# A change to a kernel

A Trainium2 kernel in raw Bass. Each change is traced through the code before it is run; then its result is given, and at the end why.

## The inputs

From the reference program:

~~~python
kernel_name = 'mk_adaln_attn_ffn_d1_seqx_r8_4520e3'
~~~

The reference program's inputs, by name, type and shape:

~~~text
x: float32 [16, 128, 128]
cond_1024: float32 [16, 128]
L0_cond_weight: float32 [128, 128]
L0_attn_w_qkv: float32 [192, 128]
L0_attn_w_proj: float32 [128, 128]
L0_attn_q_gain: float32 [16]
L0_cond2_Wx: float32 [128, 512]
L0_cond2_Wh: float32 [128, 512]
L0_cond2_b: float32 [512]
L0_ffn_clip_x: float32 [1]
L0_ffn_clip_down: float32 [1]
L0_ffn_w_gate: float32 [352, 128]
L0_ffn_w_up: float32 [352, 128]
L0_ffn_w_down: float32 [128, 352]
~~~

## The kernel

This version passes the check below. Parts that the changes do not touch are left out, as marked.

~~~python
from contextlib import ExitStack
import numpy as np
import concourse.bass as bass
from concourse import mybir
ALU = mybir.AluOpType
ACT = mybir.ActivationFunctionType
AX = mybir.AxisListType
F32 = mybir.dt.float32
# ... lines 9 to 15 stand in the diff
MAGIC = 1.5 * 2.0 ** 23
MASKED = -3.0e38
# ... lines 18 to 23 stand in the diff
    S = BLOCKS * ROWS
    HEADS = q_gain.shape[0]
    HD = D // HEADS
    KV = (w_qkv.shape[0] - D) // (2 * HD)
    REP = HEADS // KV
    NQKV = w_qkv.shape[0]
    NH = HEADS + KV
# ... lines 31 to 33 left out
    GATES = Wx.shape[1] // P
    I = w_gate.shape[0]
    IC = -(-I // P)
    I_LAST = I - (IC - 1) * P
    STACK = 32
    assert D == P and S == P and HD == 8 and REP == 4 and KV == 4 and ROWS == 32
    TOK = B * S
    BTOK = B * ROWS
    QUAD = 4 * S
    NQUAD = TOK // QUAD
# ... lines 44 to 46 left out
    BANK_STEPS = 512 // (GATES * B)
    PARTS = 3
    with ExitStack() as ctx:
        def sb(name, shape, dt):
            return ctx.enter_context(nc.sbuf_tensor(name, shape, dt))
        def sem(name):
            return ctx.enter_context(nc.semaphore(name))
        bank = [ctx.enter_context(nc.psum_tensor(f"bank{i}", [P, 512], F32)) for i in range(8)]
# ... lines 55 to 64 left out
        rope_sb = sb("rope_sb", [P, BLOCKS, 2, HD], F32)
# ... lines 66 to 68 left out
        ident_f = sb("ident_f", [P, P], F32)
        ident_h = sb("ident_h", [P, P], F16)
        ident_b = sb("ident_b", [P, P], BF16)
        zero_w = sb("zero_w", [P, P], BF16)
        diag_w = sb("diag_w", [P, (BLOCKS - 1) * ROWS + P], BF16)
        mask_rows = sb("mask_rows", [P, ROWS], BF16)
# ... lines 75 to 80 stand in the diff
        condw_sq = sb("condw_sq", [P, D], F32)
        demod = sb("demod", [P, 3, B], F32)
        mods = sb("mods", [P, 2, BLOCKS, B, ROWS], F32)
        tw = sb("tw", [P, 3, D], BF16)
# ... lines 85 to 95 left out
        sin_part = sb("sin_part", [P, 2, TILES * NH, HD], F32)
# ... lines 97 to 103 left out
        v_0 = sb("v_0", [P, TILES, KV, P], F32)
# ... lines 105 to 116 left out
        x1T = sb("x1T", [P, S, B], F32)
        wh_hi = sb("wh_hi", [P, GATES * P], F16)
        wh_lo = sb("wh_lo", [P, GATES * P], F16)
# ... lines 120 to 122 left out
        h0_f = sb("h0_f", [P, B], F32)
        gates_sb = sb("gates_sb", [P, 2, (GATES + 1) * B], F32)
        prod = sb("prod", [P, 2 * B], F32)
        o_scaled = sb("o_scaled", [P, B], F32)
# ... lines 127 to 133 stand in the diff
        fmax = sb("fmax", [P, 3, 3], F32)
# ... lines 135 to 148 stand in the diff
        hid_max = sb("hid_max", [P, S // BANK_STEPS], F32)
# ... lines 150 to 163 stand in the diff
        def heads_of(t, k):
            return t[:, k % 2, :, :].rearrange("p t (h e) -> p (t h) e", e=HD)
        def head_rows(g):
            return slice(STACK * g, STACK * (g + 1))
        def tile_b(T):
            return slice(TB * T, TB * (T + 1))
        ld_x = [sem(f"ld_x{i}") for i in range(BLOCKS)]
# ... lines 171 to 232 left out
        v_moved = [sem(f"v_moved{i}") for i in range(BLOCKS)]
# ... lines 234 to 250 left out
        x1_ready = sem("x1_ready")
# ... lines 252 to 271 left out
        hidden_hi = sem("hidden_hi")
        hidden_f = sem("hidden_f")
        hidden_lo = sem("hidden_lo")
        hid_maxed = sem("hid_maxed")
        ffn_pads = sem("ffn_pads")
        finv_ready = sem("finv_ready")
        ffn_rounded = sem("ffn_rounded")
        ffn_q = sem("ffn_q")
        fqT_psum = sem("fqT_psum")
# ... lines 281 to 294 stand in the diff
        silu_done = sem("silu_done")
        h_done = sem("h_done")
        hmaxed = sem("hmaxed")
# ... lines 298 to 316 stand in the diff
        def unit(k, u):
            return UNIT_BASE[k] + u
        def per_unit(k):
            return B // UNITS[k]
# ... lines 321 to 427 left out
        def _(sp):
            def move_values(k):
# ... lines 430 to 432 left out
                for c in range(TB):
                    src = v_tok[head_rows(c), :, :, :].rearrange("p t g e -> p t (g e)")
                    if k < 2:
                        for i in range(2):
                            rows = slice(2 * ROWS * i + ROWS * k, 2 * ROWS * i + ROWS * (k + 1))
# ... lines 438 to 457 left out
            for m, w in enumerate((w_gate, w_up)):
                sp.dma_start(ffn_nat[:, m, 0:(IC - 1) * P].rearrange("p (c d) -> p c d", c=IC - 1),
                             w[0:(IC - 1) * P, :].rearrange("(c p) d -> p c d", p=P)).then_inc(ld_ffn, 16)
                sp.dma_start(ffn_nat[0:I_LAST, m, (IC - 1) * P:IC * P], w[(IC - 1) * P:I, :]).then_inc(ld_ffn, 16)
# ... lines 462 to 464 left out
            for n, (c, part) in enumerate(STORES):
                sp.wait_ge(out_ready, n + 1)
                sp.dma_start(outT[:, c * QUAD + part.start:c * QUAD + part.stop], out_sb[:, c, part]).then_inc(stored[n], 16)
# ... lines 468 to 470 left out
        def _(gp):
            G = nc.gpsimd
            made, normed = [0], [0]
            def then(ins):
                made[0] += 1
                ins.then_inc(pool, 1)
                gp.wait_ge(pool, made[0])
            def head_norms(k, tiles):
                c = k % 2
                def then_qk(ins):
                    normed[0] += 1
                    ins.then_inc(qk_pool, 1)
                    gp.wait_ge(qk_pool, normed[0])
                if tiles.start == 0:
                    gp.wait_ge(squares_summed, 2 * k + 2)
                    then_qk(G.tensor_scalar(qk_r[:, c, 1, :], qk_r[:, c, 1, :], 1.0 / HD, FP32_EPS, ALU.mult, ALU.add))
                    gp.wait_ge(rotated, 2 * (k - 1))
                    gp.wait_ge(gain_ready, 1)
                n = tiles.stop - tiles.start
                hs = slice(NH * tiles.start, NH * tiles.stop)
# ... lines 491 to 493 left out
            def row_norms(k):
                gp.wait_ge(y_squares, TILES * (k + 1))
                G.tensor_scalar(rms_y[:, 0, :], y_sum[:, :], 1.0 / D, FP32_EPS, ALU.mult, ALU.add).then_inc(y_link, 1)
                gp.wait_ge(y_link, Y_OPS * k + 1)
                if k > 0:
                    gp.wait_ge(yn_ready, 2 + TILES * (k - 1))
                    gp.wait_ge(yn_ready_v, 2)
                G.tensor_tensor(rms_y[:, 2, :], rms_y[:, 0, :], minus_half[:, :].broadcast_to([P, TILES]), ALU.pow).then_inc(y_link, 1)
            def max_parts(k, u):
                n = unit(k, u)
                bs = slice(per_unit(k) * u, per_unit(k) * (u + 1))
                gp.wait_ge(maxed, KV * (n + 1))
                G.tensor_copy(m_stack[:, bs, :, 3 * HD], neg_max[:, bs, :]).then_inc(max_hi, 1)
                gp.wait_ge(max_hi, n + 1)
                G.tensor_tensor(m_stack[:, bs, :, 3 * HD + 1], neg_max[:, bs, :], m_stack[:, bs, :, 3 * HD],
                                ALU.subtract).then_inc(max_lo, 1)
            def normalise_0(T):
                gp.wait_ge(inverted, T + 1)
# ... lines 512 to 520 left out
            G.memset(v_tok[:, :, :, HD], 1.0).then_inc(v_pads, 1)
            then(G.memset(diag_w[:, :], 0.0))
            gp.wait_ge(demod_eps, 1)
            G.tensor_tensor(demod[:, 0, :], demod[:, 1, :], minus_half[:, :].broadcast_to([P, B]), ALU.pow).then_inc(demod_ready, 1)
# ... lines 525 to 530 left out
            for j in range(REP):
                rows = slice(ROWS * j, ROWS * (j + 1))
                then(G.affine_select(out=mask_rows[rows, :], in_=mask_rows[rows, :], compare_op=ALU.is_ge, fill=MASKED, base=0,
                                     pattern=[[-1, ROWS]], channel_multiplier=1))
                ins = G.affine_select(out=mask_cols[rows, :], in_=mask_cols[rows, :], compare_op=ALU.is_ge, fill=MASKED,
                                      base=0, pattern=[[1, ROWS]], channel_multiplier=-1)
                if j < REP - 1:
                    then(ins)
            ins.then_inc(masks, 1)
            gp.wait_ge(masks, 1)
            then(G.memset(gate_pick[:, :, :], 0.0))
            for part in range(PARTS):
                G.affine_select(out=gate_pick[:, :, :], in_=gate_pick[:, :, :], compare_op=ALU.not_equal, fill=1.0,
                                base=-GATES * part, pattern=[[-1, GATES], [0, B]], channel_multiplier=1).then_inc(masks, 1)
# ... lines 545 to 550 stand in the diff
                gp.wait_ge(ld_x[k], 16)
                G.tensor_tensor(mod_x[:, k, :, :], xT_sb[:, k, :, :], ysT[:, :].unsqueeze(2).broadcast_to([P, B, ROWS]),
                                ALU.mult).then_inc(modx_pool, 1)
            gp.wait_ge(ld_bias, 16)
            gp.wait_ge(factor_ready, 1)
            then(G.tensor_tensor(bias_g[:, 0, :], bias_sb[:, :], gate_f[:, GATES:2 * GATES], ALU.mult))
            then(G.tensor_copy(bias_part[:, 0, :], bias_g[:, 0, :]))
            then(G.tensor_tensor(bias_g[:, 1, :], bias_g[:, 0, :], bias_part[:, 0, :], ALU.subtract))
            then(G.tensor_copy(bias_part[:, 1, :], bias_g[:, 1, :]))
            G.tensor_tensor(bias_part[:, 2, :], bias_g[:, 1, :], bias_part[:, 1, :], ALU.subtract).then_inc(bias_ready, 1)
# ... lines 561 to 563 left out
            gp.wait_ge(wh_cast, 1)
            G.tensor_tensor(wh_lo[:, :], wh_sb[:, :], wh_hi[:, :], ALU.subtract).then_inc(wh_split, 1)
            head_norms(2, slice(0, TILES))
# ... lines 567 to 571 left out
            head_norms(3, slice(0, TILES // 2))
            max_parts(2, 2)
            head_norms(3, slice(TILES // 2, TILES))
            max_parts(2, 3)
            row_norms(2)
# ... lines 577 to 588 stand in the diff
            def fill(out, one, filled=pads):
                dims = list(out.shape)
                src = one
                for _ in dims[2:]:
                    src = src.unsqueeze(1)
                A.activation(out, src.broadcast_to(dims), ACT.Copy).then_inc(filled, 1)
            def qkv_out(k, h):
# ... lines 596 to 604 left out
                A.activation(qkv[:, k % 2, 2 * h:2 * h + 2, :], src[:, :, 0:NQK], ACT.Copy).then_inc(qkv_ready, 1)
# ... lines 606 to 608 left out
            def values_out(k, h):
# ... lines 610 to 619 left out
                A.activation(v_tok[:, 2 * h:2 * h + 2, :, 0:HD], src[:, :, NQK:NQKV].rearrange("p t (g e) -> p t g e", e=HD),
                             ACT.Copy).then_inc(v_tok_ready, 1)
            def values_0_spread():
# ... lines 623 to 627 left out
                for i in range(TB):
                    rows = head_rows(i)
                    A.activation(v_0[rows, :, :, STACK * i:STACK * i + HD],
                                 v_tok[rows, :, :, 0:HD], ACT.Copy).then_inc(v0_ready, 1)
# ... lines 632 to 651 left out
            def upper(k, h, part):
                ts = slice(2 * h, 2 * h + 2)
                src = heads_of(rot, k).rearrange("p (t h) e -> p t h e", t=TILES)[:, ts, :, :]
                ks = k_stack[:, k % 2, ts, :, :]
                qs = q_stack[:, k % 2, ts, :, :, :].rearrange("p t j g e -> p t (j g) e")
                if part == 0:
# ... lines 658 to 662 left out
                    A.activation(qs[:, :, :, 0:HD], src[:, :, 0:HEADS, :], ACT.Copy).then_inc(hi_ready, 1)
                else:
                    A.activation(ks[:, :, :, HD:2 * HD], src[:, :, HEADS:, :], ACT.Copy)
                    A.activation(qs[:, :, :, 2 * HD:3 * HD], src[:, :, 0:HEADS, :], ACT.Copy).then_inc(dup_ready, 1)
            def keys_out(k):
# ... lines 668 to 671 left out
                A.activation(kT[:, :, ROWS * k:ROWS * (k + 1)], src, ACT.Copy).then_inc(keysT_ready, 1)
# ... lines 673 to 689 left out
            def exps(k, u, g):
# ... lines 691 to 695 left out
                A.activation(probs[0:keys, n % 2, g, :], bank[COL_BANKS[k][g]][0:keys, :], ACT.Exp,
                             scale=gain_max[0:keys, 2:3]).then_inc(probs_ready, 1)
# ... lines 698 to 727 left out
            A.activation(ident_b[:, :], ident_f[:, :], ACT.Copy).then_inc(casts, 1)
            A.activation(ident_h[:, :], ident_f[:, :], ACT.Copy).then_inc(casts, 1)
# ... lines 730 to 732 left out
            A.activation(twT[:, 0:2, :], bank[2][:, 0:D].bitcast(BF16).rearrange("p (c d) -> p c d", c=2), ACT.Copy).then_inc(ternT_ready, 1)
# ... lines 734 to 759 left out
            scale = ac.alloc_register("gate_scale")
# ... lines 761 to 763 left out
            for part, i in GATE_SCALES:
                A.activation(wh_sb[:, part], wh_sb[:, part], ACT.Copy, scale=gate_f[:, i:i + 1]).then_inc(wh_scaled, 1)
            ac.wait_ge(wh_scaled, 2)
            A.activation(wh_hi[:, :], wh_sb[:, :], ACT.Copy).then_inc(wh_cast, 1)
            A.activation(h0_f[:, :], cond_sb[:, :], ACT.Copy, scale=H_SCALE).then_inc(h0_ready, 1)
# ... lines 769 to 778 left out
            for part, i in GATE_SCALES:
                A.activation(wx_sb[:, part], wx_sb[:, part], ACT.Copy, scale=gate_f[:, 2 + i:3 + i]).then_inc(wx_scaled, 1)
            y_square(0, 3)
            ac.wait_ge(biasT_psum, 1)
            A.activation(twT[:, 2, :], bank[5][:, 3 * P:3 * P + P // 2].bitcast(BF16), ACT.Copy).then_inc(proj_T_ready, 1)
            A.activation(bias_T[:, :], bank[5][0:PARTS * GATES, PAIRS * NV:PAIRS * NV + P // 2].bitcast(BF16),
                         ACT.Copy).then_inc(biasT_ready, 1)
# ... lines 786 to 796 left out
            def side_a(t):
# ... lines 798 to 810 left out
                for k in range(1, BLOCKS):
                    for T in range(TILES):
                        if t == Y_SQUARE_AT[k][T]:
                            y_square(k, T)
                    if t == Y_SCALE_AT[k]:
# ... lines 816 to 821 stand in the diff
                        if t == YT_AT[k][T]:
                            yT_out(k, T)
                    for u in range(UNITS[k]):
# ... lines 825 to 846 left out
                for k in (2, 3):
                    for n, (at, place) in enumerate(trig_of(k)):
# ... lines 849 to 852 left out
                if t == FROUND_AT - 1:
                    ac.wait_ge(ld_clip, 32)
                    A.activation(sig[:, :], clip_sb[:, :], ACT.Exp, scale=-1.0).then_inc(exp_clip, 1)
# ... lines 856 to 866 stand in the diff
                ac.wait_ge(finv_ready, 1)
                A.activation(fq_f[:, m, c * P:(c + 1) * P], ffn_nat[:, m, c * P:(c + 1) * P], ACT.Copy,
                             scale=finv[:, m, c:c + 1], bias=MAGIC).then_inc(ffn_rounded, 1)
            for t in range(S):
                now, nxt = t % 2, (t + 1) % 2
                ac.wait_ge(preact, t + 1)
                slot = (t % BANK_STEPS) * GATES * B
                A.activation(gates_sb[:, now, 0:GATES * B], bank[(t // BANK_STEPS) % 2][:, slot:slot + GATES * B], ACT.Tanh,
                             scale=scale).then_inc(gates_done, 1)
                if t < LAST_SLOT:
                    side_a(t)
                ac.wait_ge(cell, t + 1)
                A.activation(tanh_c[:, :], gates_sb[:, nxt, GATES * B:], ACT.Tanh, scale=0.5).then_inc(tanh_done, 1)
# ... lines 880 to 912 stand in the diff
            emptied = {b0: [] for b0 in range(8)}
            def claim(b0):
                for s, n in emptied[b0]:
                    pe.wait_ge(s, n)
                emptied[b0] = []
            def modulate(k):
# ... lines 919 to 927 left out
                E.matmul(bank[LIN_BANKS[k]][:, :], condw_sb[:, :], mod_x[:, k, :, :], start=True, stop=True).then_inc(lin_ready, 1)
# ... lines 929 to 1031 left out
            def weigh_pairs(u):
# ... lines 1033 to 1038 left out
                for c in range(TB):
                    for g in range(KV):
                        for i in range(2):
                            rows = slice(2 * ROWS * i, 2 * ROWS * (i + 1))
# ... lines 1043 to 1156 left out
            E.transpose(bank[5][:, PAIRS * NV:PAIRS * NV + P // 2].bitcast(BF16)[0:PARTS * GATES, :],
                        bias_part[:, :, :].rearrange("p c g -> p (c g)"), ident_b[:, :]).then_inc(biasT_psum, 1)
# ... lines 1159 to 1170 left out
            pe.wait_ge(modT_ready, BLOCKS)
# ... lines 1172 to 1174 left out
            pe.wait_ge(x1_ready, 1)
# ... lines 1176 to 1180 left out
            def recur(t):
# ... lines 1182 to 1188 left out
                pe.wait_ge(hidden_hi, t)
                products_of(wh_hi, h_hi)
                products_of(wh_lo, h_hi)
                pe.wait_ge(hidden_lo, t)
                products_of(wh_hi, h_lo).then_inc(preact, 1)
                chunk = t // BANK_STEPS + 1
                if chunk < S // BANK_STEPS:
                    if slot == 1:
                        fill_bias(1 - dst)
                    if slot == BANK_STEPS - GATES:
                        pe.wait_ge(x1_ready, x1_needed(chunk))
                    if slot >= BANK_STEPS - GATES:
                        fill_piece(1 - dst, chunk, slot - (BANK_STEPS - GATES))
            def side(t):
# ... lines 1203 to 1242 left out
                for _ in range(FILLER[t]):
                    E.matmul(bank[1 - ((t + 1) // BANK_STEPS) % 2][:, :], zero_w[:, :],
                             ident_b[:, :].unsqueeze(1).broadcast_to([P, 4, P]), start=False, stop=False, skip_group_check=True)
                if t == FQT_AT:
                    pe.wait_ge(ffn_q, 3)
# ... lines 1248 to 1295 stand in the diff
            done = [0]
            def mark(ins):
                done[0] += 1
                ins.then_inc(dve, 1)
            def then(ins):
                mark(ins)
                v.wait_ge(dve, done[0])
            def scale_x(k):
                v.wait_ge(ld_x[k], 16)
                V.tensor_tensor(mod_x[:, k, :, :], xT_sb[:, k, :, :], ysT[:, :].unsqueeze(2).broadcast_to([P, B, ROWS]),
                                ALU.mult).then_inc(modx_ready, 1)
            def modulated(k):
# ... lines 1308 to 1310 left out
                V.tensor_tensor(modT[:, k, :, :], bank[LIN_BANKS[k]][:, :].rearrange("p (b s) -> p b s", b=B),
                                demod[:, 0, :].unsqueeze(2).broadcast_to([P, B, ROWS]), ALU.mult).then_inc(modT_ready, 1)
            def ternary(cs, n):
# ... lines 1314 to 1323 left out
                v.wait_ge(dve, done[0])
# ... lines 1325 to 1340 left out
                elif c0 < 2:
                    V.tensor_tensor(tw[:, cs, :].rearrange(grp, e=GROUP), tr, tb, ALU.add).then_inc(tern_ready, 1)
                else:
                    order = "p (g j e) -> p g j e"
                    V.tensor_tensor(tw[:, 2, :].rearrange("p (j g e) -> p g j e", g=KV, j=REP),
                                    tw_r[:, 2, :].rearrange(order, g=KV, j=REP), tw_b[:, 2, :].rearrange(order, g=KV, j=REP),
                                    ALU.add).then_inc(tern_ready, 1)
# ... lines 1348 to 1357 left out
            def turn_cos_0(h):
# ... lines 1359 to 1364 left out
                V.tensor_tensor(heads_of(rot, 0)[:, n, :], heads_of(qkv, 0)[:, n, :],
                                rope_sb[:, 0, 0, :].unsqueeze(1).broadcast_to([P, n.stop - n.start, HD]), ALU.mult).then_inc(cos_0, 1)
            def turn_sin_0():
                out = sin_part[:, 0, :, rope_H2:]
                V.tensor_tensor(out, heads_of(qkv, 0)[:, :, 0:rope_H2],
                                rope_sb[:, 0, 1, rope_H2:].unsqueeze(1).broadcast_to([P, TILES * NH, rope_H2]), ALU.mult).then_inc(sin_0, 1)
            def sum_squares(k, h):
# ... lines 1372 to 1377 left out
                V.tensor_reduce(qk_r[:, k % 2, 1, n], heads_of(sq, k)[:, n, :], AX.X, ALU.add).then_inc(squares_summed, 1)
            def head_norm(k, n):
                c = k % 2
                x, y, tmp = qk_r[:, c, 1, :], qk_r[:, c, 0, :], qk_r[:, c, 2, :]
                if n == 0:
                    v.wait_ge(squares_summed, 2 * k + 2)
                    V.tensor_scalar(x, x, 1.0 / HD, FP32_EPS, ALU.mult, ALU.add).then_inc(qk_link, 1)
# ... lines 1385 to 1421 left out
            def lower(k, h):
# ... lines 1423 to 1425 left out
                ks = k_stack[:, k % 2, ts, :, :]
# ... lines 1427 to 1550 left out
            V.tensor_tensor(m_stack[:, :, :, 3 * HD + 1], neg_max[:, :, :], m_stack[:, :, :, 3 * HD], ALU.subtract).then_inc(max_lo, 1)
# ... lines 1552 to 1584 left out
            def side(t):
# ... lines 1586 to 1609 left out
                            if t == MUL_AT[k][h]:
                                scale_heads(k, h)
                            if t == LO_AT[k][h]:
                                lower(k, h)
# ... lines 1614 to 1620 stand in the diff
                    else:
                        mark(V.tensor_reduce(fmax[:, 2, 0:1], ffn_nat[:, 2, 0:I], AX.X, ALU.max, apply_absolute_value=True))
                if t == FMAX_AT + 3:
                    v.wait_ge(dve, done[0])
# ... lines 1625 to 1630 stand in the diff
                    mark(V.tensor_scalar(fq_f[:, m, :], fq_f[:, m, :], MAGIC + QMAX, MAGIC - QMAX - 1.0, ALU.min, ALU.max))
                if FQ_AT <= t < FQ_AT + 3:
                    m = t - FQ_AT
                    v.wait_ge(dve, done[0])
                    V.tensor_scalar(fq[:, m, :], fq_f[:, m, :], -MAGIC, None, ALU.add).then_inc(ffn_q, 1)
            for t in range(S):
                now, nxt = t % 2, (t + 1) % 2
                G = gates_sb
                v.wait_ge(gates_done, t + 1)
                V.scalar_tensor_tensor(out=prod[:, :], in0=G[:, now, 0:2 * B], scalar=1.0, in1=G[:, now, 3 * B:5 * B],
                                       op0=ALU.add, op1=ALU.mult).then_inc(products, 1)
                v.wait_ge(products, t + 1)
                V.scalar_tensor_tensor(out=G[:, nxt, 4 * B:5 * B], in0=prod[:, B:2 * B], scalar=0.5, in1=prod[:, 0:B],
                                       op0=ALU.mult, op1=ALU.add).then_inc(cell, 1)
# ... lines 1645 to 1749 stand in the diff
    cos, sin = np.cos(freqs), np.sin(freqs)
    return np.stack([np.concatenate([cos, cos], 1), np.concatenate([sin, -sin], 1)], 1).astype(np.float32)
def kernel(x, cond_1024, L0_cond_weight, L0_attn_w_qkv, L0_attn_w_proj, L0_attn_q_gain, L0_cond2_Wx, L0_cond2_Wh,
           L0_cond2_b, L0_ffn_clip_x, L0_ffn_clip_down, L0_ffn_w_gate, L0_ffn_w_up, L0_ffn_w_down):
    from concourse import bacc
    from concourse.bass_utils import run_bass_kernel_spmd
    B, S, D = x.shape
    heads = L0_attn_q_gain.shape[0]
    blocks, rows = 4, S // 4
    tables = rope_tables(S, D // heads).reshape(blocks, rows, 2, D // heads).transpose(1, 0, 2, 3)
    arrays = {
        "xT": np.transpose(x.reshape(B, blocks, rows, D), (3, 1, 0, 2)), "condT": np.transpose(cond_1024),
# ... lines 1762 to 1765 left out
        "rope": np.tile(tables, (D // rows, 1, 1, 1)),
# ... lines 1767 to 1778 left out
~~~

## The check

Each version is built for the chip and then run in the instruction-level simulator with its race detector on. The run must end, and the outputs must be finite and agree with the reference within bounds. A version can fail by a data race, a semaphore race, a deadlock, NaN or inf, wrong values, a read of memory that it has not written, or a refusal by the build. The simulator fills memory that was never written with NaN and refuses most reads of bytes that still belong to an earlier tile. The race detector takes semaphore waits and drains, with what follows from them, as order. Queue order serves between TensorE's matmuls and transposes, except in the row-tile case below; on another engine it does not order a compute instruction's write after an earlier compute instruction's read, whatever the distance. It also counts as data races, when nothing orders them, two engines on one PSUM bank and 32-partition quadrant, reads included; two matmuls from different row tiles of one tiling mode into one bank and quadrant; and two Pool instructions in which different Q7 cores both read or both write the same 16 partitions, the cores being counted from each operand's start partition. A wait on an engine's compute instruction covers its earlier compute instructions. Most reads of SBUF or PSUM bytes last written under another tensor's name are refused, padding included.

## Change 1, to the kernel above

~~~diff
--- before.py
+++ after.py
@@ -9,7 +9,7 @@
 F16 = mybir.dt.float16
 BF16 = mybir.dt.bfloat16
 I32 = mybir.dt.int32
-I8 = mybir.dt.int8
+U8 = mybir.dt.uint8
 P = 128
 ROPE_BASE = 10000.0
 QMAX = 127.0
@@ -18,6 +18,10 @@
 FP32_EPS = 2.0 ** -23
 H_SCALE = 8192.0
 GATE_ORDER_IFO = 3
+UPPER_BYTE = 0x64
+TWO_UPPER = float(np.array([UPPER_BYTE << 24 | UPPER_BYTE << 8], np.uint32).view(np.float32)[0])
+BYTE_ZERO = 128.0
+F16_ZERO = 1024.0 + BYTE_ZERO
 def adaln_attention_lstm_ffn(nc, xT, condT, cond_w, w_qkv, w_proj, q_gain, Wx, Wh, b, clip_x,
                              clip_down, w_gate, w_up, w_down, rope, outT):
     D, BLOCKS, B, ROWS = xT.shape
@@ -75,6 +79,8 @@
         mask_cols = sb("mask_cols", [P, ROWS], BF16)
         gate_pick = sb("gate_pick", [PARTS * GATES, GATES, B], BF16)
         ones_row = sb("ones_row", [1, P], F32)
+        two_upper = sb("two_upper", [P, 1], F32)
+        minus_zero = sb("minus_zero", [P, 1], F16)
         gate_k = sb("gate_k", [P, 2 * GATES], F32)
         ysT = sb("ysT", [P, B], F32)
         ys_sq = sb("ys_sq", [P, B], F32)
@@ -127,7 +133,7 @@
         tanh_c = sb("tanh_c", [P, B], F32)
         h_hi = sb("h_hi", [P, 2, B], F16)
         h_lo = sb("h_lo", [P, 2, B], F16)
-        hidden = sb("hidden", [P, TOK], F32)
+        hidden = sb("hidden", [P, TOK + 1], F32)
         wmax = sb("wmax", [P, 2], F32)
         wexp = sb("wexp", [P, 4], I32)
         gate_f = sb("gate_f", [P, 2 * GATES], F32)
@@ -135,14 +141,14 @@
         fscale = sb("fscale", [P, 3, 3], F32)
         finv = sb("finv", [P, 3, 3], F32)
         fq_f = sb("fq_f", [P, 3, 3 * P], F32)
-        fq = sb("fq", [P, 3, 3 * P], BF16)
-        fqT = sb("fqT", [P, 3, IC, P], BF16)
+        fq = sb("fq", [P, 3, 3 * P], F16)
+        fqT = sb("fqT", [P, 3, IC, P], F16)
         sig = sb("sig", [P, 2], F32)
         silu_first = sb("silu_first", [P, 2], F32)
         amax = sb("amax", [P, 8], F32)
         xscale = sb("xscale", [P, 8], F32)
         gu_scale = sb("gu_scale", [P, 2, 3], F32)
-        xq = sb("xq", [P, TOK], BF16)
+        xq = sb("xq", [P, TOK], F16)
         silu_g = sb("silu_g", [P, 2, QUAD], F32)
         h_ffn = sb("h_ffn", [P, IC, TOK], F32)
         h_max = sb("h_max", [P, NQUAD * IC], F32)
@@ -150,14 +156,16 @@
         mod_x, modT = mods[:, 0, :, :, :], mods[:, 1, :, :, :]
         kT = h_ffn[:, 0, 0:TOK // 2].bitcast(F16).rearrange("p (b k) -> p b k", b=B)
         qT_all = h_ffn[:, 2, :].bitcast(F16).rearrange("p (c b q) -> p c b q", c=2, b=B)
-        hq = mods[:, :, :, :, :].rearrange("p m k b s -> p (m k b s)")[:, 0:IC * TOK // 2].bitcast(BF16).rearrange(
+        hq = mods[:, :, :, :, :].rearrange("p m k b s -> p (m k b s)")[:, 0:IC * TOK // 2].bitcast(F16).rearrange(
             "p (k t) -> p k t", k=IC)
         xT_flat = xT_sb[:, :, :, :].rearrange("p k b s -> p (k b s)")
         silu_p = xT_flat[:, 0:2 * QUAD].rearrange("p (u t) -> p u t", u=2)
         up_p = xT_flat[:, 2 * QUAD:4 * QUAD].rearrange("p (u t) -> p u t", u=2)
         out_sb = probs[:, 0, :, :]
-        xq_8 = sin_part[:, :, :, :].rearrange("p c h e -> p (c h e)")[:, 0:TOK // 4].bitcast(I8)
-        hq_8 = v_0[:, :, :, :].rearrange("p t g e -> p (t g e)")[:, 0:IC * TOK // 4].bitcast(I8).rearrange("p (k t) -> p k t", k=IC)
+        xq_8 = xq[:, :].bitcast(U8).rearrange("p (t two) -> p t two", two=2)[:, :, 0]
+        hq_pairs = mods[:, :, :, :, :].rearrange("p m k b s -> p (m k b s)")[:, 0:IC * TOK // 2]
+        hq_8 = hq_pairs.bitcast(U8).rearrange("p (k t two) -> p k t two", k=IC, two=2)[:, :, :, 0]
+        xq_pairs = xq[:, :].bitcast(F32)
         rope_H2 = HD // 2
         factor = wexp[:, 3:4].bitcast(F32)
         tw_out = twT[:, 0:2, :].rearrange("p c d -> p (c d)")
@@ -281,14 +289,8 @@
         fqT_ready = sem("fqT_ready")
         exp_clip = sem("exp_clip")
         amax_part = sem("amax_part")
-        amax_row = sem("amax_row")
-        amax_one = sem("amax_one")
         amax_all = sem("amax_all")
         xscales = sem("xscales")
-        xrounded = sem("xrounded")
-        xrounded_v = sem("xrounded_v")
-        hrounded = sem("hrounded")
-        hrounded_v = sem("hrounded_v")
         xq_ready = sem("xq_ready")
         gu_scales = sem("gu_scales")
         gateup = sem("gateup")
@@ -298,19 +300,29 @@
         up_done = sem("up_done")
         h_pool = sem("h_pool")
         hq_ready = sem("hq_ready")
+        hq_ready_v = sem("hq_ready_v")
+        uppers = sem("uppers")
         down_psum = sem("down_psum")
         out_ready = sem("out_ready")
         stored = [sem(f"stored{i}") for i in range(NQUAD + 1)]
         GATE_SCALES = ((slice(0, GATE_ORDER_IFO * P), 0), (slice(GATE_ORDER_IFO * P, GATES * P), 1))
-        ORDER = (IC - 1,) + tuple(range(IC - 1))
-        POOLED = IC - 1
-        X_ON_ACT = (1,)
         ALL_K = slice(0, IC)
-        H_ON_ACT = ((0, slice(0, 1)), (0, slice(1, 2)), (1, ALL_K), (2, ALL_K), (3, slice(0, 1)))
-        H_ON_DVE = ((0, slice(2, 3)), (3, slice(1, 2)), (3, slice(2, 3)))
-        H_ORDER = ((0, slice(2, 3)), (0, slice(0, 1)), (0, slice(1, 2)), (3, slice(1, 3)), (1, ALL_K), (2, ALL_K), (3, slice(0, 1)))
-        H_LAST = {0: 3, 1: 5, 2: 6, 3: 7}
-        STORES = [(c, slice(0, QUAD)) for c in range(NQUAD - 1)] + [(NQUAD - 1, slice(h * QUAD // 2, (h + 1) * QUAD // 2)) for h in range(2)]
+        FFN = ((0, 1, False), (0, 0, False), (0, 2, True), (1, 1, False), (1, 2, True), (1, 0, True),
+               (2, 1, False), (2, 2, True), (2, 0, True), (3, 1, False), (3, 2, True), (3, 0, False))
+        FFN_BANK = (4, 6, 2)
+        def same_kind(n):
+            return sum(FFN[m][2] == FFN[n][2] for m in range(n))
+        def chunk_rows(k):
+            return P if k < IC - 1 else I_LAST
+        H_ON_ACT = ((0, slice(1, 2)), (1, ALL_K), (2, ALL_K))
+        H_ON_DVE = ((0, slice(0, 1)), (0, slice(2, 3)), (3, ALL_K))
+        H_COUNTS = {0: (1, 2), 1: (2, 0), 3: (0, 3), 2: (3, 0)}
+        DOWN_ORDER = (0, 1, 3, 2)
+        ZEROS_SPREAD = ((0, 4), (5, 7))
+        ZEROS_DOWN = (3, 3, 2, 0)
+        STORES = [(c, slice(0, QUAD)) for c in DOWN_ORDER[:-1]] + [(DOWN_ORDER[-1], slice(h * QUAD // 2, (h + 1) * QUAD // 2)) for h in range(2)]
+        UPPERS_AT = tuple(range(116, 124))
+        SIG_AT = 117
         UNITS = (1, 2, 4, 4)
         UNIT_BASE = tuple(sum(UNITS[:k]) for k in range(BLOCKS + 1))
         ABOVE = (4, 2, 1, 1)
@@ -545,6 +557,8 @@
                 gp.wait_ge(masks, 2 + part)
             then(G.memset(ffn_nat[I_LAST:P, 0:2, (IC - 1) * P:IC * P], 1.0))
             then(G.memset(ffn_nat[:, 2, I:IC * P], 1.0))
+            G.memset(two_upper[:, :], TWO_UPPER).then_inc(ffn_pads, 1)
+            G.memset(minus_zero[:, :], -F16_ZERO).then_inc(ffn_pads, 1)
             G.memset(h_max[:, :], 0.0).then_inc(ffn_pads, 1)
             gp.wait_ge(max_lo, 1)
             for k in (2, 3):
@@ -577,12 +591,12 @@
             for u in range(UNITS[3]):
                 max_parts(3, u)
             row_norms(3)
-            for c in range(NQUAD):
-                for i, k in enumerate(ORDER[:POOLED]):
-                    n, rows = c * POOLED + i, (P if k < IC - 1 else I_LAST)
-                    gp.wait_ge(up_done, n + 1)
-                    G.tensor_tensor(h_ffn[0:rows, k, c * QUAD:(c + 1) * QUAD], silu_p[0:rows, n % 2, :],
-                                    up_p[0:rows, n % 2, :], ALU.mult).then_inc(h_pool, 1)
+            for n, (c, k, on_pool) in enumerate(FFN):
+                if on_pool:
+                    m, rows = same_kind(n), chunk_rows(k)
+                    gp.wait_ge(up_done, m + 1)
+                    G.tensor_tensor(h_ffn[0:rows, k, c * QUAD:(c + 1) * QUAD], silu_p[0:rows, m % 2, :],
+                                    up_p[0:rows, m % 2, :], ALU.mult).then_inc(h_pool, 1)
         @block.scalar
         def _(ac):
             A = nc.scalar
@@ -816,6 +830,13 @@
                         y_scale(k, 0)
                 if FROUND_AT <= t < FROUND_AT + 5:
                     round_ffn(2 * (t - FROUND_AT))
+                if t in UPPERS_AT:
+                    n = UPPERS_AT.index(t)
+                    if n == 0:
+                        ac.wait_ge(x1_ready, 2 * BLOCKS)
+                        ac.wait_ge(ffn_pads, 3)
+                    out = xq_pairs[:, n * 512:(n + 1) * 512] if n < 2 else hq_pairs[:, (n - 2) * 512:(n - 1) * 512]
+                    A.activation(out, two_upper[:, :].broadcast_to([P, 512]), ACT.Copy).then_inc(uppers, 1)
             def side_b(t):
                 for k in range(1, BLOCKS):
                     for T in range(TILES):
@@ -856,11 +877,11 @@
                 if t == FQT_AT + 1:
                     ac.wait_ge(fqT_psum, 1)
                     A.activation(fqT[:, 0:2, :, :],
-                                 bank[4][:, 0:2 * IC * P // 2].bitcast(BF16).rearrange("p (m c d) -> p m c d", m=2, c=IC),
+                                 bank[4][:, 0:2 * IC * P // 2].bitcast(F16).rearrange("p (m c d) -> p m c d", m=2, c=IC),
                                  ACT.Copy).then_inc(fqT_ready, 1)
                 if t == FQT_AT + 2:
                     ac.wait_ge(fqT_psum, 2)
-                    A.activation(fqT[:, 2, :, :], bank[7][:, 0:IC * P // 2].bitcast(BF16).rearrange("p (c d) -> p c d", c=IC),
+                    A.activation(fqT[:, 2, :, :], bank[7][:, 0:IC * P // 2].bitcast(F16).rearrange("p (c d) -> p c d", c=IC),
                                  ACT.Copy).then_inc(fqT_ready, 1)
             def round_ffn(n):
                 m, c = n // 3, n % 3
@@ -880,33 +901,24 @@
                 if t < LAST_SLOT:
                     side_b(t)
             A.activation(silu_first[:, :], clip_sb[:, :], ACT.Silu)
-            ac.wait_ge(xscales, 1)
-            for c in X_ON_ACT:
-                tok = slice(c * QUAD, (c + 1) * QUAD)
-                A.activation(xq_8[:, tok], hidden[:, tok], ACT.Copy, scale=xscale[:, 1:2]).then_inc(xrounded, 1)
             ac.wait_ge(gu_scales, 1)
-            for c in range(NQUAD):
-                for i, k in enumerate(ORDER):
-                    n = c * IC + i
-                    ac.wait_ge(gateup, n + 1)
-                    rows = P if k < IC - 1 else I_LAST
-                    if i < POOLED:
-                        m = c * POOLED + i
-                        if m >= 2:
-                            ac.wait_ge(h_pool, m - 1)
-                        A.activation(silu_p[0:rows, m % 2, :], bank[2 + 2 * i][0:rows, :], ACT.Silu,
-                                     scale=gu_scale[0:rows, 0, k:k + 1]).then_inc(silu_done, 1)
-                        A.activation(up_p[0:rows, m % 2, :], bank[3 + 2 * i][0:rows, :], ACT.Copy,
-                                     scale=gu_scale[0:rows, 1, k:k + 1]).then_inc(up_done, 1)
-                    else:
-                        if c >= 2:
-                            ac.wait_ge(h_done, c - 1)
-                        A.activation(silu_g[:, c % 2, :], bank[2 + 2 * i][:, :], ACT.Silu,
-                                     scale=gu_scale[:, 0, k:k + 1]).then_inc(silu_done, 1)
+            for n, (c, k, on_pool) in enumerate(FFN):
+                m, rows = same_kind(n), chunk_rows(k)
+                b0 = FFN_BANK[k]
+                ac.wait_ge(gateup, 2 * n + 1)
+                if m >= 2:
+                    ac.wait_ge(h_pool if on_pool else h_done, m - 1)
+                silu = silu_p if on_pool else silu_g
+                A.activation(silu[0:rows, m % 2, :], bank[b0][0:rows, :], ACT.Silu, scale=gu_scale[0:rows, 0, k:k + 1]).then_inc(silu_done, 1)
+                if on_pool:
+                    ac.wait_ge(gateup, 2 * n + 2)
+                    A.activation(up_p[0:rows, m % 2, :], bank[b0 + 1][0:rows, :], ACT.Copy,
+                                 scale=gu_scale[0:rows, 1, k:k + 1]).then_inc(up_done, 1)
             ac.wait_ge(xscales, 2)
+            ac.wait_ge(uppers, len(UPPERS_AT))
             for c, ks in H_ON_ACT:
                 tok = slice(c * QUAD, (c + 1) * QUAD)
-                A.activation(hq_8[:, ks, tok], h_ffn[:, ks, tok], ACT.Copy, scale=xscale[:, 5:6]).then_inc(hrounded, 1)
+                A.activation(hq_8[:, ks, tok], h_ffn[:, ks, tok], ACT.Copy, scale=xscale[:, 5:6], bias=BYTE_ZERO).then_inc(hq_ready, 1)
         @block.tensor
         def _(pe):
             E = nc.tensor
@@ -1248,48 +1260,72 @@
                     claim(4)
                     for m in range(2):
                         for k in range(IC):
-                            ins = E.transpose(bank[4][:, :].bitcast(BF16)[:, (m * IC + k) * P:(m * IC + k) * P + P],
-                                              fq[:, m, k * P:(k + 1) * P], ident_b[:, :])
+                            ins = E.transpose(bank[4][:, :].bitcast(F16)[:, (m * IC + k) * P:(m * IC + k) * P + P],
+                                              fq[:, m, k * P:(k + 1) * P], ident_h[:, :])
                     ins.then_inc(fqT_psum, 1)
                 if t == FQT_AT + 1:
                     claim(7)
                     for k in range(IC):
-                        ins = E.transpose(bank[7][:, :].bitcast(BF16)[:, k * P:k * P + P], fq[:, 2, k * P:(k + 1) * P],
-                                          ident_b[:, :])
+                        ins = E.transpose(bank[7][:, :].bitcast(F16)[:, k * P:k * P + P], fq[:, 2, k * P:(k + 1) * P],
+                                          ident_h[:, :])
                     ins.then_inc(fqT_psum, 1)
             for t in range(LAST_SLOT):
                 recur(t + 1)
                 side(t)
+            def zeros_tail(b0, n):
+                for _ in range(n):
+                    E.matmul(bank[b0][:, :], zero_w[:, :], ident_b[:, :].unsqueeze(1).broadcast_to([P, 4, P]), start=True, stop=True)
             def spread_max(n):
                 pe.wait_ge(amax_part, n + 1)
-                E.transpose(bank[0][0:1, 0:P], amax[:, 4 * n:4 * n + 1], ident_f[:, :]).then_inc(amax_row, 1)
-                pe.wait_ge(amax_one, n + 1)
-                E.matmul(bank[1][:, 0:1], ones_row[:, :], amax[0:1, 4 * n + 1:4 * n + 2], start=True,
-                         stop=True).then_inc(amax_all, 1)
+                E.transpose(bank[0][:, 0:P], amax[:, 4 * n:4 * n + 1].broadcast_to([P, P]), ident_f[:, :]).then_inc(amax_all, 1)
+            def less_zero(b0, m, k, rows_in, rows_out, start):
+                w = fqT[0:rows_in, 2, k, :] if m == 2 else fqT[:, m, k, 0:rows_out]
+                E.matmul(bank[b0][0:rows_out, :], w, minus_zero[0:rows_in, :].broadcast_to([rows_in, 512]), start=start, stop=False)
+            pe.wait_ge(fqT_ready, 2)
+            pe.wait_ge(ffn_pads, 3)
+            for k in (1, 0, 2):
+                for m in range(2):
+                    less_zero(FFN_BANK[k] + m, m, k, P, chunk_rows(k), True)
             spread_max(0)
-            pe.wait_ge(fqT_ready, 2)
-            for c in range(NQUAD):
-                pe.wait_ge(xq_ready, c + 1)
-                for i, k in enumerate(ORDER):
-                    n, rows = c * IC + i, (P if k < IC - 1 else I_LAST)
+            zeros_tail(1, ZEROS_SPREAD[0][1])
+            for n, (c, k, on_pool) in enumerate(FFN):
+                if c != FFN[max(n - 1, 0)][0] or n == 0:
+                    pe.wait_ge(xq_ready, c + 1)
+                b0, rows = FFN_BANK[k], chunk_rows(k)
+                if c >= 1:
+                    last = [m for m in range(n) if FFN[m][1] == k][-1]
+                for m in range(2):
                     if c >= 1:
-                        pe.wait_ge(silu_done, n - IC + 1)
-                        if i < POOLED:
-                            pe.wait_ge(up_done, (c - 1) * POOLED + i + 1)
+                        if m == 0:
+                            pe.wait_ge(silu_done, last + 1)
                         else:
-                            pe.wait_ge(h_done, c)
-                    for m in range(2):
-                        ins = E.matmul(bank[2 + 2 * i + m][0:rows, :], fqT[:, m, k, 0:rows],
-                                       xq[:, c * QUAD:(c + 1) * QUAD], start=True, stop=True)
-                    ins.then_inc(gateup, 1)
+                            pe.wait_ge(up_done if FFN[last][2] else h_done, same_kind(last) + 1)
+                        less_zero(b0 + m, m, k, P, rows, True)
+                    E.matmul(bank[b0 + m][0:rows, :], fqT[:, m, k, 0:rows], xq[:, c * QUAD:(c + 1) * QUAD],
+                             start=False, stop=True).then_inc(gateup, 1)
+            zeros_tail(1, ZEROS_SPREAD[1][0])
+            pe.wait_ge(silu_done, len(FFN))
+            pe.wait_ge(up_done, sum(f[2] for f in FFN))
+            for c in (0, 1, 2):
+                for k in range(IC):
+                    less_zero(2 + c, 2, k, chunk_rows(k), P, k == 0)
+            pe.wait_ge(h_done, sum(not f[2] for f in FFN))
+            for k in range(IC):
+                less_zero(5, 2, k, chunk_rows(k), P, k == 0)
             spread_max(1)
-            for c in range(NQUAD):
-                pe.wait_ge(hq_ready, H_LAST[c])
+            zeros_tail(1, ZEROS_SPREAD[1][1])
+            for n, c in enumerate(DOWN_ORDER):
+                on_act, on_dve = H_COUNTS[c]
+                if on_act:
+                    pe.wait_ge(hq_ready, on_act)
+                if on_dve:
+                    pe.wait_ge(hq_ready_v, on_dve)
                 for k in range(IC):
-                    rows = P if k < IC - 1 else I_LAST
+                    rows = chunk_rows(k)
                     ins = E.matmul(bank[2 + c][:, :], fqT[0:rows, 2, k, :], hq[0:rows, k, c * QUAD:(c + 1) * QUAD],
-                                   start=(k == 0), stop=(k == IC - 1))
+                                   start=False, stop=(k == IC - 1))
                 ins.then_inc(down_psum, 1)
+                zeros_tail(1, ZEROS_DOWN[n])
         @block.vector
         def _(v):
             V = nc.vector
@@ -1614,7 +1650,7 @@
                 if FMAX_AT <= t < FMAX_AT + 3:
                     m = t - FMAX_AT
                     v.wait_ge(ld_ffn, 80)
-                    v.wait_ge(ffn_pads, 1)
+                    v.wait_ge(ffn_pads, 3)
                     if m < 2:
                         mark(V.tensor_reduce(fmax[:, m, :], ffn_nat[:, m, :].rearrange("p (c d) -> p c d", c=3), AX.X, ALU.max,
                                              apply_absolute_value=True))
@@ -1625,6 +1661,10 @@
                     then(V.tensor_copy(fmax[:, 2, 1:3], fmax[:, 2, 0:1].broadcast_to([P, 2])))
                     then(V.tensor_scalar(fscale[:, :, :], fmax[:, :, :], 1.0 / QMAX, None, ALU.mult))
                     V.reciprocal(finv[:, :, :], fscale[:, :, :]).then_inc(finv_ready, 1)
+                if t == SIG_AT:
+                    v.wait_ge(exp_clip, 1)
+                    then(V.tensor_scalar(sig[:, :], sig[:, :], 1.0, None, ALU.add))
+                    then(V.reciprocal(sig[:, :], sig[:, :]))
                 if FCLIP_AT <= t < FCLIP_AT + 3:
                     m = t - FCLIP_AT
                     v.wait_ge(ffn_rounded, 3 * (m + 1))
@@ -1645,105 +1685,96 @@
                 V.tensor_scalar(o_scaled[:, :], G[:, now, 2 * B:3 * B], 1.0, H_SCALE / 2, ALU.add, ALU.mult).then_inc(o_ready, 1)
                 v.wait_ge(tanh_done, t + 1)
                 v.wait_ge(o_ready, t + 1)
-                V.tensor_tensor(h_hi[:, now, :], o_scaled[:, :], tanh_c[:, :], ALU.mult).then_inc(hidden_hi, 1)
+                if t < S - 1:
+                    V.tensor_tensor(h_hi[:, now, :], o_scaled[:, :], tanh_c[:, :], ALU.mult).then_inc(hidden_hi, 1)
                 hs = hidden[:, t * B:(t + 1) * B]
                 V.tensor_tensor(hs, o_scaled[:, :], tanh_c[:, :], ALU.mult).then_inc(hidden_f, 1)
                 v.wait_ge(hidden_f, t + 1)
-                V.tensor_tensor(h_lo[:, now, :], hs, h_hi[:, now, :], ALU.subtract).then_inc(hidden_lo, 1)
-                if t % BANK_STEPS == BANK_STEPS - 1:
+                if t < S - 1:
+                    V.tensor_tensor(h_lo[:, now, :], hs, h_hi[:, now, :], ALU.subtract).then_inc(hidden_lo, 1)
+                if t % BANK_STEPS == BANK_STEPS - 1 and t < S - 1 or t == S - 2:
                     piece = t // BANK_STEPS
-                    V.tensor_reduce(hid_max[:, piece:piece + 1], hidden[:, piece * BANK_STEPS * B:(piece + 1) * BANK_STEPS * B],
+                    V.tensor_reduce(hid_max[:, piece:piece + 1], hidden[:, piece * BANK_STEPS * B:(t + 1) * B],
                                     AX.X, ALU.max, apply_absolute_value=True).then_inc(hid_maxed, 1)
+                if t == S - 2:
+                    v.wait_ge(hid_maxed, S // BANK_STEPS)
+                    V.tensor_reduce(hidden[:, TOK:TOK + 1], hid_max[:, :], AX.X, ALU.max).then_inc(hid_maxed, 1)
                 if t < LAST_SLOT:
                     side(t)
-            v.wait_ge(hid_maxed, S // BANK_STEPS)
-            def spread_max(n, clip_col):
+            v.wait_ge(hid_maxed, S // BANK_STEPS + 1)
+            V.tensor_reduce(amax[:, 0:1], hidden[:, (S - 1) * B:TOK + 1], AX.X, ALU.max, apply_absolute_value=True).then_inc(amax_part, 1)
+            def spread_max(n):
                 k = 4 * n
-                v.wait_ge(amax_row, n + 1)
-                V.tensor_reduce(amax[0:1, k + 1:k + 2], bank[0][0:1, 0:P], AX.X, ALU.max).then_inc(amax_one, 1)
                 v.wait_ge(amax_all, n + 1)
-                then(V.tensor_scalar(xscale[:, k:k + 1], bank[1][:, 0:1], sig[:, clip_col:clip_col + 1], 1.0 / QMAX, ALU.mult, ALU.mult))
+                then(V.tensor_reduce(amax[:, k + 1:k + 2], bank[0][:, 0:P], AX.X, ALU.max))
+                then(V.tensor_scalar(xscale[:, k:k + 1], amax[:, k + 1:k + 2], sig[:, n:n + 1], 1.0 / QMAX, ALU.mult, ALU.mult))
                 V.reciprocal(xscale[:, k + 1:k + 2], xscale[:, k:k + 1]).then_inc(xscales, 1)
                 v.wait_ge(xscales, n + 1)
-            V.tensor_reduce(amax[:, 0:1], hid_max[:, :], AX.X, ALU.max).then_inc(amax_part, 1)
-            v.wait_ge(exp_clip, 1)
-            then(V.tensor_scalar(sig[:, :], sig[:, :], 1.0, None, ALU.add))
-            then(V.reciprocal(sig[:, :], sig[:, :]))
-            spread_max(0, 0)
-            then(V.tensor_scalar(xscale[:, 0:1], xscale[:, 0:1], 1.0 / H_SCALE, None, ALU.mult))
-            V.tensor_scalar(gu_scale[:, :, :], fscale[:, 0:2, :], xscale[:, 0:1], None, ALU.mult).then_inc(gu_scales, 1)
-            for c in range(NQUAD):
+            def round_x(c):
                 tok = slice(c * QUAD, (c + 1) * QUAD)
-                if c in X_ON_ACT:
-                    v.wait_ge(xrounded, X_ON_ACT.index(c) + 1)
-                else:
-                    V.tensor_scalar(xq_8[:, tok], hidden[:, tok], xscale[:, 1:2], None, ALU.mult).then_inc(xrounded_v, 1)
-                    v.wait_ge(xrounded_v, c + 1 - sum(a < c for a in X_ON_ACT))
-                V.tensor_copy(xq[:, tok], xq_8[:, tok]).then_inc(xq_ready, 1)
+                V.tensor_scalar(xq_8[:, tok], hidden[:, tok], xscale[:, 1:2], BYTE_ZERO, ALU.mult, ALU.add).then_inc(xq_ready, 1)
+            def direct(n):
+                c, k, _ = FFN[n]
+                rows = chunk_rows(k)
+                v.wait_ge(silu_done, n + 1)
+                v.wait_ge(gateup, 2 * n + 2)
+                V.scalar_tensor_tensor(out=h_ffn[0:rows, k, c * QUAD:(c + 1) * QUAD], in0=bank[FFN_BANK[k] + 1][0:rows, :],
+                                       scalar=gu_scale[0:rows, 1, k:k + 1], in1=silu_g[0:rows, same_kind(n) % 2, :],
+                                       op0=ALU.mult, op1=ALU.mult).then_inc(h_done, 1)
+            def largest(n):
+                c, k, on_pool = FFN[n]
+                rows = chunk_rows(k)
+                v.wait_ge(h_pool if on_pool else h_done, same_kind(n) + 1)
+                V.tensor_reduce(h_max[0:rows, n:n + 1], h_ffn[0:rows, k, c * QUAD:(c + 1) * QUAD], AX.X,
+                                ALU.max, apply_absolute_value=True).then_inc(hmaxed, 1)
+            spread_max(0)
+            v.wait_ge(uppers, len(UPPERS_AT))
+            round_x(0)
+            V.tensor_scalar(gu_scale[:, :, :], fscale[:, 0:2, :], xscale[:, 0:1], 1.0 / H_SCALE, ALU.mult, ALU.mult).then_inc(gu_scales, 1)
             v.wait_ge(gu_scales, 1)
-            def largest(c, i):
-                k = ORDER[i]
-                rows = P if k < IC - 1 else I_LAST
-                if i < POOLED:
-                    v.wait_ge(h_pool, c * POOLED + i + 1)
-                else:
-                    v.wait_ge(h_done, c + 1)
-                V.tensor_reduce(h_max[0:rows, c * IC + i:c * IC + i + 1], h_ffn[0:rows, k, c * QUAD:(c + 1) * QUAD], AX.X,
-                                ALU.max, apply_absolute_value=True).then_inc(hmaxed, 1)
-            v.wait_ge(ffn_pads, 1)
-            for c in range(NQUAD):
-                k = ORDER[POOLED]
-                if c >= 1:
-                    largest(c - 1, POOLED - 1)
-                if c == NQUAD - 1:
-                    largest(c, 0)
-                v.wait_ge(silu_done, (c + 1) * IC)
-                V.scalar_tensor_tensor(out=h_ffn[:, k, c * QUAD:(c + 1) * QUAD], in0=bank[3 + 2 * POOLED][:, :],
-                                       scalar=gu_scale[:, 1, k:k + 1], in1=silu_g[:, c % 2, :],
-                                       op0=ALU.mult, op1=ALU.mult).then_inc(h_done, 1)
-                if c < NQUAD - 1:
-                    for i in range(POOLED - 1):
-                        largest(c, i)
-                largest(c, POOLED)
-            largest(NQUAD - 1, POOLED - 1)
-            v.wait_ge(hmaxed, NQUAD * IC)
+            round_x(1)
+            round_x(2)
+            v.wait_ge(ffn_pads, 3)
+            direct(0)
+            largest(0)
+            direct(1)
+            largest(1)
+            round_x(3)
+            largest(2)
+            direct(3)
+            largest(3)
+            largest(4)
+            direct(6)
+            largest(6)
+            largest(5)
+            largest(7)
+            direct(9)
+            largest(8)
+            largest(9)
+            direct(11)
+            largest(11)
+            largest(10)
+            v.wait_ge(hmaxed, len(FFN))
             V.tensor_reduce(amax[:, 4:5], h_max[:, :], AX.X, ALU.max).then_inc(amax_part, 1)
-            spread_max(1, 1)
-            then(V.tensor_scalar(xscale[:, 2:3], fscale[:, 2, 0:1], xscale[:, 4:5], None, ALU.mult))
+            spread_max(1)
             def round_h(n):
                 c, ks = H_ON_DVE[n]
                 tok = slice(c * QUAD, (c + 1) * QUAD)
-                V.tensor_scalar(hq_8[:, ks, tok], h_ffn[:, ks, tok], xscale[:, 5:6], None, ALU.mult).then_inc(hrounded_v, 1)
-            def whole_h(n, on_act, on_dve):
-                c, ks = H_ORDER[n]
-                tok = slice(c * QUAD, (c + 1) * QUAD)
-                if on_act:
-                    v.wait_ge(hrounded, on_act)
-                if on_dve:
-                    v.wait_ge(hrounded_v, on_dve)
-                V.tensor_copy(hq[:, ks, tok], hq_8[:, ks, tok]).then_inc(hq_ready, 1)
+                V.tensor_scalar(hq_8[:, ks, tok], h_ffn[:, ks, tok], xscale[:, 5:6], BYTE_ZERO, ALU.mult, ALU.add).then_inc(hq_ready_v, 1)
             def add_x1(n):
                 c, part = STORES[n]
                 at = c * QUAD
-                v.wait_ge(down_psum, c + 1)
+                v.wait_ge(down_psum, DOWN_ORDER.index(c) + 1)
                 V.scalar_tensor_tensor(out=out_sb[:, c, part], in0=bank[2 + c][:, part], scalar=xscale[:, 2:3],
                                        in1=x1T[:, :, :].rearrange("p s b -> p (s b)")[:, at + part.start:at + part.stop],
                                        op0=ALU.mult, op1=ALU.add).then_inc(out_ready, 1)
             round_h(0)
-            whole_h(0, None, 1)
-            whole_h(1, 1, None)
-            whole_h(2, 2, None)
             round_h(1)
+            mark(V.tensor_scalar(xscale[:, 2:3], fscale[:, 2, 0:1], xscale[:, 4:5], None, ALU.mult))
             round_h(2)
-            whole_h(3, None, 3)
-            whole_h(4, 3, None)
-            add_x1(0)
-            whole_h(5, 4, None)
-            add_x1(1)
-            whole_h(6, 5, None)
-            add_x1(2)
-            add_x1(3)
-            add_x1(4)
+            v.wait_ge(dve, done[0])
+            for n in range(len(STORES)):
+                add_x1(n)
 def rope_tables(seq, head_dim):
     inv_freq = (np.float32(1.0) / np.float32(ROPE_BASE) ** (np.arange(0, head_dim, 2, dtype=np.float32) / np.float32(head_dim))).astype(np.float32)
     freqs = np.outer(np.arange(seq, dtype=np.float32), inv_freq).astype(np.float32)
~~~

### Trace

1. Hunks in order.
   - Dtypes and constants: I8 becomes U8. New are UPPER_BYTE, TWO_UPPER, BYTE_ZERO = 128 and F16_ZERO = 1152.
   - Buffers: `two_upper`, `minus_zero` and a TOK+1 column in `hidden`; fq, fqT, xq and hq become F16; `xq_8`/`hq_8` become the low bytes of xq and of the mods view.
   - Semaphores: the rounding and amax_row/one ones go; `hq_ready_v` and `uppers` come. New tables: FFN, FFN_BANK, H_COUNTS, DOWN_ORDER.
   - Pool: two more memsets on `ffn_pads`; products follow FFN.
   - ACT: upper bytes at t = 116..123; F16 copies of fqT; a new silu loop; u8 rounding.
   - PE: F16 transposes, `less_zero`, a one-step `spread_max`, zero fillers, new gate/up and down loops.
   - DVE: ffn_pads 3, sig moved to t = 117, no h_hi/h_lo at t = 127, split maxima, a new tail.

2. Sizes. `assert D == P and S == P`, QUAD = 4·S = 512, and a 512-column bank holding B·ROWS gives B = 16, TOK = 2048, NQUAD = 4. GATES·B = 64 with four gates, so BANK_STEPS = 8 and hid_max has 16 pieces.

3. Does the byte trick give the right number? TWO_UPPER is the fp32 with bits 0x64006400, a normal number, so an fp32 Copy keeps it. Each F16 half is 0x6400 = 1024. Writing u8 at even bytes (little end) gives 1024 + (128 + q) = 1152 + q, exact in F16 below 2048. `less_zero` adds weight·(-1152), and -1152 is exact in F16. Weights up to 127 are exact too. The correction terms are multiples of 128, and weights of mixed sign keep the sums near 10^6, well inside fp32. The u8 range 0..255 is q in -128..127, the same range as int8 had, given the same saturating conversion. The Trainium skill does not say how the conversion saturates.

4. Are all upper bytes written first? n = 0, 1 cover xq_pairs 0:1024 (2048 F16). n = 2..7 cover hq_pairs 0:3072 = 3·2048/2. DVE runs `v.wait_ge(uppers, len(UPPERS_AT))` before round_x(0), and ACT waits for the same count before H_ON_ACT. PE reaches both through xq_ready, hq_ready and hq_ready_v.

5. Is mods free at t = 116? `ac.wait_ge(x1_ready, 2 * BLOCKS)` precedes the first write. The producers of x1_ready are left out. PE itself waits x1_needed(15) at t = 116 (chunk 15, slot 4), so all x1 is due by then. mod_x's printed PE reader feeds modT, which precedes all x1. The count 8 itself lies on unseen lines.

6. ffn_pads: Pool increments it for two_upper, minus_zero and h_max, in that order. Every printed waiter asks for 3, which covers all three and the ffn_nat memsets before them.

7. Could sig at t = 117 deadlock? exp_clip comes from ACT's `if t == FROUND_AT - 1:`. The value is left out, but rounding, three clips, three FQ slots and FQT_AT+2 must all fit by t = 126, which points to FROUND_AT around 115 or earlier. No printed line contradicts 117.

8. Last LSTM steps. Pieces 0..14 close at t = 7..119 and piece 15 at t = 126 with hidden[1920:2032]: 16 increments. Then `v.wait_ge(hid_maxed, 16)` and a reduction to column 2048, count 17. The tail waits 17 and reads 2032:2049, which is step 127 (waited on through hidden_f 128) plus that column. recur(127) waits hidden_hi/lo 127, which steps 0..126 supply.

9. Are the banks free for the early `less_zero`? PE has passed recur(127), whose hidden_lo 127 covers all DVE work to step 126 and, through tanh_done 127, ACT's earlier sides. Banks 4 and 7 were read for fqT, closed by `pe.wait_ge(fqT_ready, 2)`. Order k = 1, 0, 2 opens banks 6,7, 4,5 and 2,3 with start=True.

10. spread_max(0): `amax[:, 0:1].broadcast_to([P, P])` transposed puts amax[j] at column j on every row, and DVE's X max is the global one. Bank 0 was last read by ACT at t = 119. Zero fillers use bank 1, whose last reader (tanh of t = 127) is covered by amax_part. spread_max(1) overwrites bank 0 after amax_part 2, later than DVE's earlier read. Step 0 along the free axis is an ordinary element step.

11. Gate/up loop. Direct n are 0,1,3,6,9,11; Pool n are 2,4,5,7,8,10.
    - n = 3 (c=1, k=1): last = 0, waits silu_done 1 then h_done 1.
    - n = 5 (k=0): last = 1, h_done 2.
    - n = 9: last = 6, silu_done 7, h_done 4.
    - n = 11: last = 8, up_done 5.
    Each bank's reader is awaited before `less_zero` restarts it, so no PE write meets an ACT or DVE read. gateup is two per n; ACT waits 2n+1, DVE and the up copy 2n+2.

12. Deadlock here? DVE finishes round_x(2) before direct(0), and round_x(3) before direct(3); PE's n = 6 needs xq_ready 3 and n = 9 needs 4. ACT's n = 3 (m=2) needs h_done 1, n = 11 (m=5) h_done 4; Pool n = 5 needs h_pool 1. direct(6) before largest(5) needs only ACT's n = 6, whose Pool waits do not depend on DVE. Every wait points backward. The twelve `largest` calls cover 0..11 once each.

13. Down banks. Banks 2, 3 had n = 10 (both ACT reads: silu_done 12, up_done 6), bank 4 had n = 11's silu, bank 5 its DVE read, closed by `h_done` 6. Groups open with k == 0 and continue with start=False over all 128 rows.

14. Down counts: c=0 needs ACT 1 and DVE 2; c=1 ACT 2; c=3 DVE 3; c=2 ACT 3. These match H_ON_ACT and H_ON_DVE. add_x1 uses `DOWN_ORDER.index(c) + 1`, and STORES follows the same order on SP.

15. Scalars. xscale[:, 2] is marked and then waited on before add_x1. gu_scale folds 1/H_SCALE in place of the removed rescale. xscale[:, 1] stays in hidden's units, as before. hq reads stop at I_LAST rows for k = 2, so bytes rounded from old qT data on higher partitions are not consumed.

16. Legality: ACT Copy with an immediate bias and pointer scale has the same form as round_ffn's MAGIC. U8 may start at any byte. F16 transposes write F16 into banks, dense and even. GpSimd touches no PSUM.

17. Weighing: no printed line yields a fault. The riskiest new access is ACT writing upper bytes over mods while the recurrence still runs, closed by the x1_ready wait; the hidden constants behind it and behind t = 117 are the remaining uncertainty. The forecast is a pass.

Verdict before the run: it passes the check (chance of passing: 82 in 100).

### Result

The version passed the check.

## Why change 1 passed

A near version produced NaN or inf:

~~~text
NonfiniteError: fqT has 14158 nonfinite elements, 86.41357421875%
~~~

From that version to this one:

~~~diff
--- before.py
+++ after.py
@@ -878,5 +878,5 @@
                     ac.wait_ge(fqT_psum, 1)
                     A.activation(fqT[:, 0:2, :, :],
-                                 bank[4][:, 0:2 * IC * P // 2].bitcast(BF16).rearrange("p (m c d) -> p m c d", m=2, c=IC),
+                                 bank[4][:, 0:2 * IC * P // 2].bitcast(F16).rearrange("p (m c d) -> p m c d", m=2, c=IC),
                                  ACT.Copy).then_inc(fqT_ready, 1)
                 if t == FQT_AT + 2:
~~~

The change moves the rounded FFN weights from BF16 to F16 along a whole chain: `fq`, the transposes, the PSUM views and `fqT`. A PSUM bank holds only bytes, so a view that reads them for their values must name the dtype that wrote them. The easiest link to miss is ACT's read of bank 4. PE writes through `bank[4][:, :].bitcast(F16)`, and the line that keeps the read right is `bank[4][:, 0:2 * IC * P // 2].bitcast(F16)`.

The near version reads that bank through `bitcast(BF16)`, correct while `fq` was BF16. The shapes still agree, so nothing is refused. F16 8.0 is 0x4800; as BF16 those bits mean 2^17 = 131072, beyond F16's largest finite value, 65504, so the copy into F16 `fqT` gives inf. 7.0 (0x4700) becomes 32768 and stays finite. Every weight of magnitude 8 or more therefore turns nonfinite.

That fits the message: 14158 elements at 86.41% is a 128 by 128 operand of 16384, likely one `fqT[:, m, k, 0:rows_out]` slice read by `less_zero`; the message names only `fqT`. The rule comes from the code and the two formats. The near version was not run on a chip.

The trace in hindsight. The forecast was right, on semaphore and bank counts that recount correctly. The risk shown by the near run was closed only on one side: step 16 says "F16 transposes write F16 into banks, dense and even" about the writer, and step 1 only lists "F16 copies of fqT"; no step sets ACT's read view against PE's write view.

No step's conclusion is false, but two steps are worded too widely. Step 12 says that direct(6) "needs only ACT's n = 6"; it also waits `gateup` 14, PE's second matmul of n = 6, which needs `h_done` 3 from direct(3), so that wait points backward too. Step 9's `hidden_lo` 127 covers DVE only as far as `h_lo` of step 126; the two maxima after it in that step are not covered, but they touch no bank.

Steps 5 and 7 rested on left-out lines: the producers of `x1_ready`, and FROUND_AT, which was guessed. Step 3's "near 10^6" is an estimate. The pass settles these for the simulator: no deadlock at t = 117, no race on mods, and values within bounds.

To carry over. When a change alters the dtype of data passed through PSUM, pair each writer's `bitcast` with each reader's: a reader left on another 2-byte format has the same shape, builds, and can turn ordinary values into inf.
